# Macaron block: regrouped probability-weighting matmuls on TensorE, moved `y_bank` reads on ScalarE, and a new spread of the row-max units over the steps

A Trainium2 kernel in raw Bass, reviewed for correctness before it was run.

## The reference

~~~python
import numpy as np
import jax
import jax.numpy as jnp
def _softmax(x, axis=-1):
    return jax.nn.softmax(x, axis=axis)
def _gelu(x):
    return jax.nn.gelu(x, approximate=True)
def _silu(x):
    return jax.nn.silu(x)
def _sigmoid(x):
    return jax.nn.sigmoid(x)
def _layernorm(x, axis=-1, eps=1e-05):
    m = jnp.mean(x, axis=axis, keepdims=True)
    v = jnp.var(x, axis=axis, keepdims=True)
    return (x - m) / jnp.sqrt(v + eps)
def _scatter_add(tgt, idx, src, axis=0):
    return tgt.at[idx].add(src)
def _segment_sum(src, seg, n):
    return jax.ops.segment_sum(src, seg, n)
kernel_name = 'mk_macaron_d1_jaxref_r8_867f2d'
def setup_inputs(seed: int=0):
    np.random.seed(seed)
    _w = jnp.asarray
    def _L0_attn_setup():
        import jax, jax.numpy as jnp
        import numpy as np
        B, L, D = (2, 256, 128)
        H, HD = (16, 64)
        LD = 32
        key = jax.random.key(seed)
        ks = jax.random.split(key, 6)
        s = lambda fan_in: 1.0 / np.sqrt(fan_in)
        x_bld = jax.random.normal(ks[0], (B, L, D), dtype=jnp.float32)
        Wq = jax.random.normal(ks[1], (D, H, HD), dtype=jnp.float32) * s(D)
        Wkv_down = jax.random.normal(ks[2], (D, LD), dtype=jnp.float32) * s(D)
        Wk_up = jax.random.normal(ks[3], (LD, H, HD), dtype=jnp.float32) * s(LD)
        Wv_up = jax.random.normal(ks[4], (LD, H, HD), dtype=jnp.float32) * s(LD)
        Wout = jax.random.normal(ks[5], (H, HD, D), dtype=jnp.float32) * s(H * HD)
        return {'x_bld': x_bld, 'Wq': Wq, 'Wkv_down': Wkv_down, 'Wk_up': Wk_up, 'Wv_up': Wv_up, 'Wout': Wout}
    _L0_attn_in = _L0_attn_setup()
    def _L0_ffn_setup():
        import jax, jax.numpy as jnp
        import numpy as np
        INT4_QMAX = 7.0
        def simulate_quantize_int4(w):
            scale = jnp.max(jnp.abs(w)) / INT4_QMAX
            q = jnp.clip(jnp.round(w / scale), -8.0, 7.0)
            return q * scale
        key = jax.random.key(seed)
        k_x, k_w, k_bias, k_a, k_b = jax.random.split(key, 5)
        d_in, features, rank = (128, 128, 16)
        x = jax.random.normal(k_x, (4, 1024, d_in), dtype=jnp.float32)
        kernel = jax.random.normal(k_w, (d_in, features), dtype=jnp.float32)
        bias = jax.random.normal(k_bias, (features,), dtype=jnp.float32)
        a = jax.random.normal(k_a, (d_in, rank), dtype=jnp.float32) * (1.0 / np.sqrt(d_in))
        b = jax.random.normal(k_b, (rank, features), dtype=jnp.float32) * 0.01
        return {'x': x, 'kernel': kernel, 'bias': bias, 'a': a, 'b': b}
    _L0_ffn_in = _L0_ffn_setup()
    _d = {'L0_attn_x_bld': _L0_attn_in['x_bld'], 'L0_attn_Wq': _L0_attn_in['Wq'], 'L0_attn_Wkv_down': _L0_attn_in['Wkv_down'], 'L0_attn_Wk_up': _L0_attn_in['Wk_up'], 'L0_attn_Wv_up': _L0_attn_in['Wv_up'], 'L0_attn_Wout': _L0_attn_in['Wout'], 'L0_ffn_kernel': _L0_ffn_in['kernel'], 'L0_ffn_bias': _L0_ffn_in['bias'], 'L0_ffn_a': _L0_ffn_in['a'], 'L0_ffn_b': _L0_ffn_in['b']}
    _x0 = _d['L0_attn_x_bld']
    _d['L0_attn_x_bld'] = jax.random.normal(jax.random.fold_in(jax.random.key(seed), 1), (16, 512, 128), dtype=_x0.dtype)
    del _x0
    return _d
def reference(L0_attn_x_bld, L0_attn_Wq, L0_attn_Wkv_down, L0_attn_Wk_up, L0_attn_Wv_up, L0_attn_Wout, L0_ffn_kernel, L0_ffn_bias, L0_ffn_a, L0_ffn_b):
    def _L0_attn_ref(x_bld, Wq, Wkv_down, Wk_up, Wv_up, Wout):
        import jax, jax.numpy as jnp
        import numpy as np
        B, L, D = (2, 256, 128)
        H, HD = (16, 64)
        LD = 32
        q_blhd = jnp.einsum('bld,dhk->blhk', x_bld, Wq)
        latent_bll = jnp.einsum('bld,dc->blc', x_bld, Wkv_down)
        k_blhd = jnp.einsum('blc,chk->blhk', latent_bll, Wk_up)
        v_blhd = jnp.einsum('blc,chk->blhk', latent_bll, Wv_up)
        attn = jnp.einsum('bqhd,bkhd->bhqk', q_blhd, k_blhd) / jnp.sqrt(jnp.asarray(HD, dtype=x_bld.dtype))
        l = x_bld.shape[1]
        mask = (jnp.arange(l)[None, :] <= jnp.arange(l)[:, None])[None, None]
        neg_inf = jnp.finfo(attn.dtype).min
        attn = jax.nn.softmax(jnp.where(mask, attn, neg_inf), axis=-1)
        y_blhd = jnp.einsum('bhqk,bkhd->bqhd', attn, v_blhd)
        return jnp.einsum('bqhd,hdo->bqo', y_blhd, Wout)
    def _L0_ffn_ref(x, kernel, bias, a, b):
        import jax, jax.numpy as jnp
        import numpy as np
        INT4_QMAX = 7.0
        def simulate_quantize_int4(w):
            scale = jnp.max(jnp.abs(w)) / INT4_QMAX
            q = jnp.clip(jnp.round(w / scale), -8.0, 7.0)
            return q * scale
        w = simulate_quantize_int4(kernel)
        y = jnp.einsum('bsd,df->bsf', x, w) + bias
        lora = jnp.einsum('bsr,rf->bsf', jnp.einsum('bsd,dr->bsr', x, a), b)
        return y + lora
    x = L0_attn_x_bld
    x = x + 0.5 * _L0_ffn_ref(_layernorm(x, axis=-1), L0_ffn_kernel, L0_ffn_bias, L0_ffn_a, L0_ffn_b)
    x = x + _L0_attn_ref(_layernorm(x, axis=-1), L0_attn_Wq, L0_attn_Wkv_down, L0_attn_Wk_up, L0_attn_Wv_up, L0_attn_Wout)
    x = x + 0.5 * _L0_ffn_ref(_layernorm(x, axis=-1), L0_ffn_kernel, L0_ffn_bias, L0_ffn_a, L0_ffn_b)
    return x
_drawn_inputs = setup_inputs
def setup_inputs(seed=0):
    import zlib
    import numpy as np
    out = dict(_drawn_inputs(seed))
    spreads = {}
    factors = {'L0_ffn_a': 8.0, 'L0_ffn_b': 8.0}
    for name, (base, spread) in spreads.items():
        noise = np.random.default_rng([zlib.crc32(name.encode()), seed]).standard_normal(out[name].shape)
        drawn = base * np.exp(spread * noise) if base else spread * noise
        out[name] = jnp.asarray(drawn.astype(out[name].dtype))
    for name, factor in factors.items():
        out[name] = (out[name] * factor).astype(out[name].dtype)
    return out
~~~

## The kernel before

This version passed the check below.

Parts that the change does not touch are left out, as marked.

~~~python
from contextlib import ExitStack
import concourse.bass as bass
from concourse import mybir
F32 = mybir.dt.float32
F32R = mybir.dt.float32r
ALU = mybir.AluOpType
ACT = mybir.ActivationFunctionType
AX = mybir.AxisListType
P = 128
B, L, D = 16, 512, 128
H, HD, LD = 16, 64, 32
RANK = 16
TT = L // P
HG = P // LD
G = H // HG
EPS = 1e-5
QMAX = 7.0
MASKED = -3.0e38
ROUND = 1.5 * 2.0 ** 23
KS = 3 * LD
KM = KS + 1
F_UNITS = 9
HALF = H // 2
RING = 3
MAX_TILES = HALF * TT
A_DELAY = 6
A_ORDER = ([(0, i) for i in range(MAX_TILES)] + [(1, i) for i in range(A_DELAY)] + [(0, None)]
           + [(1, i) for i in range(A_DELAY, MAX_TILES)] + [(1, None)])
A_UNITS = len(A_ORDER)
A_TURNS = A_UNITS // RING
MAX_T = [A_ORDER.index((half, None)) for half in range(2)]
T_UNITS = 3
STEPS = G * TT
SHARED = [L // (L - P * j) for j in range(TT)]
SHARED = [n - n % 2 if n > 1 else 1 for n in SHARED]
GROUP_SCORES = sum(HG // n for n in SHARED)
SCORES = G * GROUP_SCORES
DMA = 16
Q_DMAS = 3 * HG
def wait_batch(eng, sem, t, off, per, k):
    if isinstance(t, int):
        if t * per + off * per + k > 0:
            eng.wait_ge(sem, t * per + off * per + k)
    else:
        eng.wait_ge(sem, t * per + (off * per + k))
def nth(par):
    return DMA // 2, DMA - DMA // 2 * par
A_SHARE = [0, 4, 3, 2, 2, 3, 6, 7, 4, 5, 5, 6, 5, 4, 5, 4]
assert sum(A_SHARE) == A_UNITS - 1 and len(A_SHARE) == STEPS
def units_of(s):
    first = sum(A_SHARE[:s])
    return list(range(first, first + A_SHARE[s]))
def score_unit(s, e):
    g, j = divmod(s, TT)
    return g * GROUP_SCORES + sum(HG // n for n in SHARED[:j]) + e // SHARED[j]
FRONT_AT = [1, 2, 5, 6, 8, 9, 11, 13, 14]
TAIL_AT = [7, 10, 12]
LAG = 2
BUFS = 4
def macaron_block(nc, x, wq, wkv_down, wk_up, wv_up, wout, ffn_w, ffn_bias, ffn_a, ffn_b, out):
    ctx = ExitStack()
    with ctx:
        def sb(name, shape, dt=F32):
            return ctx.enter_context(nc.sbuf_tensor(name, shape, dt))
        def sem(name):
            return ctx.enter_context(nc.semaphore(name))
        x_tiles = x.rearrange("b (i p) d -> b p i d", p=P)
        out_tiles = out.rearrange("b (i p) d -> b p i d", p=P)
        wq_in = sb("wq_in", [P, H * HD])
        wk_in = sb("wk_in", [LD, H * HD])
        wv_in = sb("wv_in", [LD, H * HD])
        wout_in = sb("wout_in", [P, H // 2, D])
        wkv3 = sb("wkv3", [P, 3, LD])
        ffn_in = sb("ffn_in", [P, D])
        a_in = sb("a_in", [P, RANK])
        b_in = sb("b_in", [RANK, D])
        half_bias = sb("half_bias", [P, D])
        identity = sb("identity", [P, P])
        ones = sb("ones", [P, P])
        neg_half = sb("neg_half", [P, TT])
        group_ones = sb("group_ones", [P, G, LD])
        corner = sb("corner", [P, L])
        wq_t = sb("wq_t", [P, H // 2, D])
        wk_t = sb("wk_t", [P, H // 2, LD])
        wv_t = sb("wv_t", [P, H // 2, LD])
        a_t = sb("a_t", [RANK, P])
        w_query = sb("w_query", [P, H // 2, 2, LD])
        w_out = sb("w_out", [P, G, D])
        w_ffn = sb("w_ffn", [P, D])
        absmax = sb("absmax", [P, 4])
        quant = sb("quant", [P, 2, D])
        x_in = sb("x_in", [P, 2, TT, D])
        xb = sb("xb", [P, TT, D])
        x1 = sb("x1", [P, 2, TT, D])
        x1_back = sb("x1_back", [P, TT, D])
        x2 = sb("x2", [P, TT, D])
        x2b = sb("x2b", [P, TT, D])
        x3 = sb("x3", [P, TT, D])
        f_stats = sb("f_stats", [P, 2, TT, 6])
        f_mv = sb("f_mv", [P, 2, TT, 2])
        f_var = sb("f_var", [P, 2, TT])
        f_rstd = sb("f_rstd", [P, 2, TT])
        f_shift = sb("f_shift", [P, 2, TT])
        t_stats = sb("t_stats", [P, TT, 6])
        t_mv = sb("t_mv", [P, TT, 2])
# ... lines 106 to 126 left out
        banks = [ctx.enter_context(nc.psum_tensor(f"bank{i}", [P, L], F32)) for i in range(8)]
# ... lines 128 to 155 left out
        exp_done = sem("exp_done")
        p_ready = sem("p_ready")
        pv_done = sem("pv_done")
        y_full = sem("y_full")
        y_free = sem("y_free")
# ... lines 161 to 172 left out
        waits_passed = sem("waits_passed")
        def wait_batch_alone(eng, sem, t, off, per, k):
            wait_batch(eng, sem, t, off, per, k)
            eng.sem_inc(waits_passed, 1)
        def stages(t):
            known = isinstance(t, int)
            return [not known or 0 <= t + off < B for off in (0, 1, 2, -1)]
        def is_first(t):
            return isinstance(t, int) and t == -2
        def front_bank(t, u):
            own = (score0, score1, y_bank, den_bank)
            return own[u - 3] if is_first(t) and 3 <= u < 3 + G else aux
        LOOP_FROM, LOOP_TO = 2, B - 4
        def rounds(eng, one_round):
# ... lines 187 to 195 left out
        def _(sp):
# ... lines 197 to 210 left out
            def one_round(t, par):
                attend, top, prep, end = stages(t)
                def place_max(half):
                    wait_batch_alone(sp, a_free[MAX_T[half] % RING], t, 1 - half, A_TURNS, MAX_T[half] // RING + 1)
                    dst = q_stack[(1 + half + par) % 2][KS:KM, half * HALF:(half + 1) * HALF, :]
                    sp.dma_start(dst.rearrange("o h (i q) -> o (h i) q", q=P).bitcast(F32),
                                 max_t[half][:].bitcast(F32)).then_inc(max_landed[half], DMA)
                if attend:
                    place_max(1)
                if top:
                    wait_batch_alone(sp, f_free, t, 1, F_UNITS, 9)
                    wait_batch_alone(sp, pv_done, t, -1, STEPS, STEPS)
                    sp.dma_start(lat[1 - par][:], lat_staged[:]).then_inc(lat_landed, DMA)
                if end:
                    wait_batch_alone(sp, x1_saved[1 - par], t, -1, *nth(1 - par))
                    wait_batch_alone(sp, t_free, t, -2, T_UNITS, 1)
# ... lines 227 to 245 left out
                if top:
                    place_max(0)
                if end:
                    wait_batch_alone(sp, t_free, t, -1, T_UNITS, 3)
                    sp.dma_start(out_tiles[t - 1], x3[:]).then_inc(out_stored, DMA)
# ... lines 251 to 260 left out
        def _(pool):
# ... lines 262 to 275 left out
            def one_round(t, par):
                attend, top, prep, end = stages(t)
                def scale_and_bias(moments, per, off, mv, var, rstd, shift, chain, links, done):
                    wait_batch_alone(pool, moments, t, off, per, per)
                    nc.gpsimd.tensor_scalar(var, mv[:, :, 1], EPS, None, ALU.add).then_inc(chain, 1)
                    nc.gpsimd.tensor_scalar(shift[:, 0], mv[:, :, 0], -1.0, None, ALU.mult).then_inc(chain, 1)
                    wait_batch(pool, chain, t, off, links, links - 1)
                    nc.gpsimd.tensor_tensor(rstd, var, neg_half[:], ALU.pow).then_inc(chain, 1)
                    wait_batch(pool, chain, t, off, links, links)
                    nc.gpsimd.tensor_tensor(shift[:, 1], shift[:, 0], rstd, ALU.mult).then_inc(done, 1)
                def scale_y(g):
# ... lines 287 to 289 left out
                    nc.gpsimd.tensor_tensor(y_norm[:, g, :], y_sb[:, g, :], y_norm[:, g, :], ALU.mult).then_inc(y_normed, 1)
                for s in range(STEPS):
                    if prep and s == 0:
                        wait_batch_alone(pool, f_moments, t, 2, 2, 1)
# ... lines 294 to 299 left out
                    if prep and s == FRONT_AT[1] + 2:
                        wait_batch(pool, f_normed, t, 1, 2, 2)
                        scale_and_bias(f_moments, 2, 2, f_mv[:, 1], f_var[:, 1], f_rstd[:, 1], f_shift,
                                       f_pool, 4, f_rstd_made)
                    if end and s == LAG + 3:
                        scale_y(0)
                        scale_y(1)
                    if end and s == LAG + 4:
                        scale_y(2)
                        scale_y(3)
                    if end and s == TAIL_AT[0] + 2:
                        wait_batch(pool, t_normed, t, -2, 1, 1)
                        scale_and_bias(t_moments, 1, -1, t_mv, t_var[:], t_rstd[:], t_shift, t_pool, 3, t_rstd_made)
                    if attend:
                        n = min(P, L)
                        wait_batch_alone(pool, exp_done, t, 0, SCORES, score_unit(s, HG - 1) + 1)
                        diag = probs[s % BUFS][:, :, 0:n]
                        nc.gpsimd.affine_select(out=diag, in_=diag, compare_op=ALU.is_ge, fill=0.0, base=0,
                                                pattern=[[0, HG], [1, n]], channel_multiplier=-1).then_inc(p_ready, 1)
                    if end and s == TAIL_AT[1]:
                        wait_batch(pool, t_free, t, -1, T_UNITS, 1)
                        nc.gpsimd.tensor_tensor(x2b[:], x2[:], half_bias[:, None, :].broadcast_to([P, TT, D]),
                                                ALU.add).then_inc(x2b_made, 1)
            rounds(pool, one_round)
        @block.scalar
        def _(act):
            def one_round(t, par):
                attend, top, prep, end = stages(t)
                def read_max(half):
                    v = MAX_T[half]
                    wait_batch(act, a_full, t, 1 - half, A_UNITS, v + 1)
                    wait_batch(act, max_landed[half], t, 1 - half, DMA, 0)
                    nc.scalar.activation(max_t[half][:], ring[v % RING][0:MAX_TILES, 0:P], ACT.Copy,
                                         scale=-1.0).then_inc(a_free[v % RING], 1)
                def exp(s, e):
                    n, heads = L - P * (s % TT), SHARED[s % TT]
                    if e % heads:
                        return
                    u = score_unit(s, e)
                    wait_batch(act, s_full, t, 0, SCORES, u + 1)
                    if e == 0:
                        wait_batch(act, pv_done, t, 0, STEPS, s - BUFS + 1)
                    nc.scalar.activation(probs[s % BUFS][:, e:e + heads, 0:n],
                                         scores[u % 2][:, 0:heads * n].rearrange("p (e q) -> p e q", e=heads),
                                         ACT.Exp).then_inc(exp_done, 1)
                def read_y(off, g):
                    wait_batch(act, y_full, t, off, G, g + 1)
                    wait_batch(act, y_normed, t, off - 1, G, g + 1)
                    nc.scalar.activation(y_sb[:, g, :], y_bank[:], ACT.Copy).then_inc(y_free, 1)
                def normalise(dst, src, rstd, shift, tiles):
                    for i in tiles:
                        last = nc.scalar.activation(dst[:, i, :], src[:, i, :], ACT.Identity, bias=shift[:, 1, i:i + 1],
                                                    scale=rstd[:, i:i + 1])
                    return last
                for s in range(STEPS):
                    if attend:
                        exp(s, 0)
                    if prep and s == FRONT_AT[2]:
                        wait_batch(act, f_full, t, 2, F_UNITS, 1)
                        wait_batch(act, f_rstd_made, t, 2, 2, 2)
                        normalise(xn, x1[:, par], f_rstd[:, 1], f_shift, range(TT // 2))
                    if end and s == TAIL_AT[1]:
                        wait_batch(act, t_rstd_made, t, -1, 1, 1)
                        normalise(xn3, x2, t_rstd, t_shift, range(TT // 2))
                    if s == LAG and end:
                        wait_batch(act, pv_done, t, -1, STEPS, STEPS)
                        nc.scalar.activation(den[:], den_bank[:], ACT.Copy).then_inc(den_free, 1)
                    if s == 1 and attend:
                        read_max(1)
                    if top and s and MAX_T[0] in units_of(s - 1):
                        read_max(0)
                    if attend:
                        exp(s, 1)
                    if end and s - 1 == TAIL_AT[1]:
                        wait_batch(act, t_full, t, -1, T_UNITS, 2)
                        nc.scalar.activation(xn3_t[:], aux[:], ACT.Copy).then_inc(t_free, 1)
                    if prep and s - 1 in FRONT_AT:
                        u = FRONT_AT.index(s - 1)
                        wait_batch(act, f_full, t, 2, F_UNITS, u + 1)
                        if u in (0, 2):
                            nc.scalar.activation(xn_t[:], front_bank(t, u)[:], ACT.Copy).then_inc(f_free, 1)
                        elif 3 <= u < 3 + G:
                            wait_batch(act, q_stacked[(u - 3) // 2], t, 2, Q_DMAS * DMA, 0)
                            nc.scalar.activation(q_high[:, u - 3, :], front_bank(t, u)[:], ACT.Copy).then_inc(qh_made, 1)
                        elif u == 3 + G:
                            wait_batch(act, keys_landed, t, 2, DMA, 0)
                            nc.scalar.activation(keys_staged[:], front_bank(t, u)[0:KS, :], ACT.Copy).then_inc(kh_made, 1)
                        elif u == 4 + G:
                            wait_batch(act, lat_landed, t, 2, DMA, 0)
                            nc.scalar.activation(lat_staged[:].rearrange("p i c -> p (i c)"), front_bank(t, u)[:, 0:TT * LD],
                                                 ACT.Copy).then_inc(f_free, 1)
                    if prep and s == FRONT_AT[2]:
                        normalise(xn, x1[:, par], f_rstd[:, 1], f_shift, range(TT // 2, TT)).then_inc(f_normed, 1)
                    if end and s == TAIL_AT[1]:
                        normalise(xn3, x2, t_rstd, t_shift, range(TT // 2, TT)).then_inc(t_normed, 1)
                    if attend:
                        exp(s, 2)
                    if s == LAG - 1 and end:
                        read_y(-1, G - 1)
                    if s >= LAG and (s - LAG + 1) % TT == 0 and attend:
                        read_y(0, (s - LAG) // TT)
                    if attend:
                        exp(s, 3)
            rounds(act, one_round)
        @block.tensor
        def _(pe):
            pe.wait_ge(ffn_loaded, 4 * DMA)
            pe.wait_ge(const_made, 9 + G)
            nc.tensor.transpose(score0[0:RANK, 0:P], a_in[:], identity[:])
            pe.wait_ge(w_dve, 2)
            nc.tensor.transpose(score1[0:1, 0:P], absmax[:, 0:1], identity[:]).then_inc(w_pe, 1)
            pe.wait_ge(w_loaded, 7 * DMA)
            for j in range(H // 2):
                nc.tensor.transpose(ring[j // 4][:, (j % 4) * P:(j % 4 + 1) * P], wq_in[:, j * P:(j + 1) * P], identity[:])
                nc.tensor.transpose(ring[2][:, j * LD:(j + 1) * LD], wk_in[:, j * P:(j + 1) * P], identity[0:LD, 0:LD])
                last = nc.tensor.transpose(aux[:, j * LD:(j + 1) * LD], wv_in[:, j * P:(j + 1) * P], identity[0:LD, 0:LD])
            last.then_inc(w_pe, 1)
            pe.wait_ge(w_dve, 3)
            nc.tensor.matmul(score0[:, 0:D], a_t[:], b_in[:], start=True, stop=True)
            nc.tensor.matmul(score1[:, 0:1], ones[0:1, :], absmax[0:1, 2:3], start=True, stop=True).then_inc(w_pe, 1)
            pe.wait_ge(w_dve, 4)
            for odd, (q_bank, o_bank) in enumerate(((ring[0], y_bank), (ring[1], den_bank))):
                rows = slice(odd * HD, (odd + 1) * HD)
                for j in range(H // 2):
                    e, g = (2 * j + odd) % HG, (2 * j + odd) // HG
                    nc.tensor.matmul(q_bank[:, j * LD:(j + 1) * LD], wq_t[rows, j, :], wk_t[rows, j, :],
                                     start=True, stop=True)
                    last = nc.tensor.matmul(o_bank[e * LD:(e + 1) * LD, g * D:(g + 1) * D], wv_t[rows, j, :],
                                            wout_in[rows, j, :], start=True, stop=True)
            last.then_inc(w_pe, 1)
            pe.wait_ge(w_dve, 5)
            def one_round(t, par):
                attend, top, prep, end = stages(t)
                def score(s, e):
                    g, j = divmod(s, TT)
                    n, heads = L - P * j, SHARED[j]
                    if e % heads:
                        return
                    u = score_unit(s, e)
                    if e == 0 and j == 0 and g % 2 == 0:
                        wait_batch(pe, max_landed[g // 2], t, 0, DMA, DMA)
                    wait_batch(pe, exp_done, t, 0, SCORES, u - 1)
                    for i in range(heads):
                        last = nc.tensor.matmul(scores[u % 2][:, i * n:(i + 1) * n], keys[par][:, j * P:(j + 1) * P],
                                                q_stack[par][:, g * HG + e + i, j * P:L], start=True, stop=True)
                    last.then_inc(s_full, 1)
                def weigh_latents(off, s):
                    g, j = divmod(s, TT)
                    wait_batch(pe, p_ready, t, off, STEPS, s + 1)
                    if s == 0:
                        wait_batch(pe, lat_landed, t, off, DMA, DMA)
                    if j == 0:
                        wait_batch(pe, y_free, t, off, G, g)
                    for e in range(HG):
                        last = nc.tensor.matmul(y_bank[e * LD:(e + 1) * LD, j * P:L], lat[(par + off) % 2][:, j, :],
                                         probs[s % BUFS][:, e, 0:L - P * j], start=(j == 0), stop=(j == TT - 1))
                    if j == TT - 1:
                        last.then_inc(y_full, 1)
                def weigh_ones(off, s):
                    g, j = divmod(s, TT)
                    if s == 0:
                        wait_batch(pe, den_free, t, off, 1, 0)
                    for e in range(HG):
                        last = nc.tensor.matmul(den_bank[e * LD:(e + 1) * LD, j * P:L], group_ones[:, g, :],
                                                probs[s % BUFS][:, e, 0:L - P * j], start=(s == 0), stop=(s == STEPS - 1))
                    last.then_inc(pv_done, 1)
                def max_unit(v):
                    half, i = A_ORDER[v]
                    off, bank = 1, ring[v % RING]
                    if v == MAX_T[1]:
                        off = 0
                    wait_batch(pe, a_free[v % RING], t, off, A_TURNS, v // RING)
                    if i is None:
                        for w in (v - 1, v - 2) if half else ():
                            wait_batch(pe, a_free[w % RING], t, off, A_TURNS, w // RING + 1)
                        nc.tensor.transpose(bank[0:MAX_TILES, 0:P], maxima[:, half * MAX_TILES:(half + 1) * MAX_TILES],
                                            identity[:]).then_inc(a_full, 1)
                        return
                    if i == 0:
                        wait_batch(pe, q_stacked[half], t, 1, Q_DMAS * DMA, Q_DMAS * DMA)
                        if half == 0:
                            wait_batch(pe, keys_landed, t, 1, DMA, DMA)
                    h, j = half * HALF + i // TT, i % TT
                    nc.tensor.matmul(bank[:, 0:P * (j + 1)], q_stack[1 - par][0:KS, h, j * P:(j + 1) * P],
                                     keys[1 - par][0:KS, 0:P * (j + 1)], start=True, stop=True).then_inc(a_full, 1)
                def front_unit(u):
                    bank = front_bank(t, u)
                    if is_first(t) and 3 <= u <= 3 + G:
                        pe.wait_ge(w_dve, 6)
                        pe.wait_ge(f_free, 3)
                    else:
                        wait_batch(pe, f_free, t, 2, F_UNITS, u)
                    turns = sum(s <= FRONT_AT[u] for s in TAIL_AT)
                    if end:
                        wait_batch(pe, t_free, t, -1, T_UNITS, turns)
                    if u in (0, 2):
                        wait_batch(pe, f_normed, t, 2, 2, 1 + u // 2)
                        for i in range(TT):
                            last = nc.tensor.transpose(bank[:, i * P:(i + 1) * P], xn[:, i, :], identity[:])
                    elif u == 1:
                        for i in range(TT):
                            last = nc.tensor.matmul(bank[:, i * D:(i + 1) * D], xn_t[:, i * P:(i + 1) * P], w_ffn[:],
                                                    start=True, stop=True)
                    elif u < 7:
                        w = w_query[:, 2 * (u - 3):2 * (u - 2)].rearrange("p j e c -> p (j e c)")
                        last = nc.tensor.matmul(bank[:], w, xn_t[:], start=True, stop=True)
                    elif u == 7:
                        last = nc.tensor.matmul(bank[0:KS, :], wkv3[:].rearrange("p r c -> p (r c)"), xn_t[:],
                                                start=True, stop=True)
                    else:
                        for i in range(TT):
                            last = nc.tensor.matmul(bank[:, i * LD:(i + 1) * LD], xn_t[:, i * P:(i + 1) * P],
                                                    wkv3[:, 0, :], start=True, stop=True)
                    last.then_inc(f_full, 1)
                def tail_waits(u):
                    wait_batch(pe, t_free, t, -1, T_UNITS, u)
                    if prep:
                        turns = sum(s < TAIL_AT[u] for s in FRONT_AT)
                        wait_batch(pe, f_free, t, 2, F_UNITS, turns)
                    elif u == 0:
                        pe.wait_ge(f_free, F_UNITS * B)
                def project_out(i):
                    if i == 0:
                        tail_waits(0)
                        wait_batch(pe, y_normed, t, -1, G, G)
                    for g in range(G):
                        last = nc.tensor.matmul(aux[:, i * D:(i + 1) * D], y_norm[:, g, i * P:(i + 1) * P],
                                                w_out[:, g, :], start=(g == 0), stop=(g == G - 1))
                    if i == TT - 1:
                        last.then_inc(t_full, 1)
                def tail_unit(u):
                    tail_waits(u)
                    if u == 1:
                        wait_batch(pe, t_normed, t, -1, 1, 1)
                        for i in range(TT):
                            last = nc.tensor.transpose(aux[:, i * P:(i + 1) * P], xn3[:, i, :], identity[:])
                    else:
                        for i in range(TT):
                            last = nc.tensor.matmul(aux[:, i * D:(i + 1) * D], xn3_t[:, i * P:(i + 1) * P], w_ffn[:],
                                                    start=True, stop=True)
                    last.then_inc(t_full, 1)
                for s in range(STEPS):
                    tiles = units_of(s) if top else []
                    slots = 6 + (TT if s == TAIL_AT[0] else 0)
                    def max_units(slot):
                        for n, v in enumerate(tiles):
                            if n * slots // len(tiles) == slot:
                                max_unit(v)
                    off, back = (0, s - LAG) if s >= LAG else (-1, s - LAG + STEPS)
                    weigh = attend if s >= LAG else end
                    if attend:
                        score(s, 0)
                    max_units(0)
                    if attend:
                        score(s, 1)
                    max_units(1)
                    if weigh:
                        weigh_latents(off, back)
                        weigh_ones(off, back)
                    max_units(2)
                    if attend:
                        score(s, 2)
                    max_units(3)
                    max_units(4)
                    if attend:
                        score(s, 3)
                        if s == 0:
                            max_unit(MAX_T[1])
                    max_units(5)
                    if end and s in TAIL_AT[1:]:
                        tail_unit(TAIL_AT.index(s))
                    if s == TAIL_AT[0]:
                        for i in range(TT):
                            if end:
                                project_out(i)
                            max_units(6 + i)
                    if prep and s in FRONT_AT:
                        front_unit(FRONT_AT.index(s))
            rounds(pe, one_round)
        @block.vector
        def _(dve):
            nc.vector.memset(keys[0][KS:KM, :].bitcast(F32), 1.0).then_inc(const_made, 1)
            nc.vector.memset(keys[1][KS:KM, :].bitcast(F32), 1.0).then_inc(const_made, 1)
            dve.wait_ge(ffn_loaded, 4 * DMA)
            nc.vector.tensor_scalar(half_bias[:], half_bias[:], 0.5, None, ALU.mult).then_inc(w_dve, 1)
            nc.vector.tensor_reduce(absmax[:, 0:1], ffn_in[:], AX.X, ALU.max, apply_absolute_value=True).then_inc(w_dve, 1)
            dve.wait_ge(x_loaded[0], DMA)
            for i in range(TT):
                last = nc.vector.bn_stats(f_stats[:, 0, i, :], x_in[:, 0, i, :])
            last.then_inc(f_dve, 1)
            dve.wait_ge(f_dve, 1)
            for i in range(TT):
                last = nc.vector.bn_aggr(f_mv[:, 0, i, :], f_stats[:, 0, i, :])
            last.then_inc(f_moments, 1)
            chain = [0]
            def link(ins):
                chain[0] += 1
                ins.then_inc(w_chain, 1)
                dve.wait_ge(w_chain, chain[0])
            dve.wait_ge(w_pe, 1)
            nc.vector.tensor_copy(a_t[:], score0[0:RANK, 0:P])
            link(nc.vector.tensor_reduce(absmax[0:1, 1:2], score1[0:1, 0:P], AX.X, ALU.max))
            nc.vector.tensor_scalar(absmax[0:1, 2:3], absmax[0:1, 1:2], 1.0 / QMAX, None, ALU.mult).then_inc(w_dve, 1)
            dve.wait_ge(w_pe, 2)
            for i in range(2):
                nc.vector.tensor_copy(wq_t[:, i * 4:(i + 1) * 4, :].rearrange("p j d -> p (j d)"), ring[i][:])
            nc.vector.tensor_copy(wk_t[:].rearrange("p j c -> p (j c)"), ring[2][:, 0:H // 2 * LD])
            nc.vector.tensor_copy(wv_t[:].rearrange("p j c -> p (j c)"), aux[:, 0:H // 2 * LD]).then_inc(w_dve, 1)
            dve.wait_ge(w_pe, 3)
            link(nc.vector.tensor_copy(absmax[:, 3:4], score1[:, 0:1]))
            link(nc.vector.reciprocal(absmax[:, 1:2], absmax[:, 3:4]))
            link(nc.vector.tensor_scalar(quant[:, 0], ffn_in[:], absmax[:, 1:2], ROUND, ALU.mult, ALU.add))
            link(nc.vector.tensor_scalar(quant[:, 1], quant[:, 0], -ROUND, QMAX, ALU.add, ALU.min))
            link(nc.vector.tensor_scalar(quant[:, 0], quant[:, 1], -QMAX - 1.0, absmax[:, 3:4], ALU.max, ALU.mult))
            link(nc.vector.tensor_tensor(quant[:, 1], score0[:, 0:D], quant[:, 0], ALU.add))
            nc.vector.tensor_scalar(w_ffn[:], quant[:, 1], 0.5, None, ALU.mult).then_inc(w_dve, 1)
            dve.wait_ge(f_rstd_made, 1)
            for i in range(TT):
                last = nc.vector.tensor_scalar(xn[:, i, :], x_in[:, 0, i, :], f_mv[:, 0, i, 0:1], f_rstd[:, 0, i:i + 1],
                                               ALU.subtract, ALU.mult)
            last.then_inc(f_normed, 1)
            dve.wait_ge(w_pe, 4)
            for odd, (q_bank, o_bank) in enumerate(((ring[0], y_bank), (ring[1], den_bank))):
                last = nc.vector.tensor_scalar(w_query[:, :, odd, :],
                                               q_bank[:, 0:H // 2 * LD].rearrange("p (j c) -> p j c", c=LD),
                                               HD ** -0.5, None, ALU.mult)
                for e in (odd, odd + 2):
# ... lines 627 to 629 left out
            def one_round(t, par):
                attend, top, prep, end = stages(t)
                def statistics(src, stats, chain):
                    for i in range(TT):
                        last = nc.vector.bn_stats(stats[:, i, :], src[:, i, :])
                    last.then_inc(chain, 1)
                def moments(stats, mv, chain, per, k, off, done):
                    wait_batch_alone(dve, chain, t, off, per, k)
                    for i in range(TT):
                        last = nc.vector.bn_aggr(mv[:, i, :], stats[:, i, :])
# ... lines 640 to 656 left out
                def spread(g):
                    if g == 0:
                        wait_batch_alone(dve, den_made, t, -1, TT + G, TT)
                    nc.vector.stream_shuffle(y_norm[:, g, :], den_inv[:], [g] * LD).then_inc(den_made, 1)
                for s in range(STEPS):
                    tiles = units_of(s) if top else []
                    for v in tiles[:1]:
                        max_unit(v)
# ... lines 665 to 675 left out
                    if prep and s == FRONT_AT[1] + 1:
# ... lines 677 to 679 left out
                        nc.vector.tensor_tensor(x1[:, par].rearrange("p i d -> p (i d)"), aux[:],
                                                xb[:].rearrange("p i d -> p (i d)"), ALU.add).then_inc(f_free, 1)
                    if end:
                        if s == LAG:
                            invert(0)
                        elif s == LAG + 2:
                            invert(3)
                        elif s == LAG + 3:
                            spread(2)
                        elif s == TAIL_AT[0] + 1:
                            wait_batch(dve, t_full, t, -1, T_UNITS, 1)
                            wait_batch(dve, x1_loaded, t, -1, DMA, DMA)
                            nc.vector.tensor_tensor(x2[:].rearrange("p i d -> p (i d)"), aux[:],
                                                    x1_back[:].rearrange("p i d -> p (i d)"), ALU.add).then_inc(t_free, 1)
                        elif s == TAIL_AT[2] + 1:
                            wait_batch(dve, t_full, t, -1, T_UNITS, 3)
                            wait_batch(dve, x2b_made, t, -1, 1, 1)
# ... lines 697 to 711 left out
                    if prep and s == FRONT_AT[1] + 1:
                        wait_batch(dve, f_free, t, 2, F_UNITS, 2)
                        statistics(x1[:, par], f_stats[:, 1], f_dve)
                    if end and s == TAIL_AT[0] + 1:
                        wait_batch(dve, t_free, t, -1, T_UNITS, 1)
                        statistics(x2, t_stats, t_dve)
                    if end and s == LAG + 2:
                        spread(0)
                    if end and s == LAG + 3:
                        spread(3)
                    for v in tiles[2:3]:
                        max_unit(v)
                    if prep and s == FRONT_AT[1] + 1:
                        moments(f_stats[:, 1], f_mv[:, 1], f_dve, 2, 2, 2, f_moments)
                    if end and s == TAIL_AT[0] + 1:
                        moments(t_stats, t_mv, t_dve, 1, 1, -1, t_moments)
                    if end and s == LAG:
                        invert(1)
                    if end and s == LAG + 2:
                        spread(1)
                    for v in tiles[3:4]:
                        max_unit(v)
                    if end and s == LAG + 1:
                        invert(2)
                    for v in tiles[4:]:
                        max_unit(v)
            rounds(dve, one_round)
_INS = ['L0_attn_x_bld', 'L0_attn_Wq', 'L0_attn_Wkv_down', 'L0_attn_Wk_up', 'L0_attn_Wv_up', 'L0_attn_Wout',
        'L0_ffn_kernel', 'L0_ffn_bias', 'L0_ffn_a', 'L0_ffn_b']
_OUTS = [((16, 512, 128), 'float32')]
def kernel(**inputs):
# ... lines 743 to 748 left out
    for name in _INS:
        a = _np.ascontiguousarray(inputs[name])
        arrays[f"in_{name}_dram"] = a
        args.append(nc.dram_tensor(f"in_{name}_dram", a.shape, _mybir.dt.from_np(a.dtype), kind="ExternalInput").ap())
    for i, (shape, dtype) in enumerate(_OUTS):
        dt = _mybir.dt.from_np(_np.dtype(dtype))
        args.append(nc.dram_tensor(f"out_{i}_dram", shape, dt, kind="ExternalOutput").ap())
# ... lines 756 to 760 left out
~~~

## The change

The change batches the matmuls that weigh latents and ones. Steps are weighed in pairs or turns at every second step, so that consecutive matmuls share a stationary operand more often. `pv_done` moves to whichever of the two accumulations comes last for a step, and ScalarE reads `y_bank` at steps 2, 6, 10 and 14 to match. `A_SHARE` is redrawn so that, from step 4 on, steps with weighing take more max units and steps without weighing take fewer.

~~~diff
--- before.py
+++ after.py
@@ -44,9 +44,9 @@
     else:
         eng.wait_ge(sem, t * per + (off * per + k))
 def nth(par):
     return DMA // 2, DMA - DMA // 2 * par
-A_SHARE = [0, 4, 3, 2, 2, 3, 6, 7, 4, 5, 5, 6, 5, 4, 5, 4]
+A_SHARE = [0, 4, 4, 4, 5, 3, 5, 3, 6, 3, 6, 4, 6, 4, 5, 3]
 assert sum(A_SHARE) == A_UNITS - 1 and len(A_SHARE) == STEPS
 def units_of(s):
     first = sum(A_SHARE[:s])
     return list(range(first, first + A_SHARE[s]))
@@ -363,8 +363,11 @@
                         normalise(xn3, x2, t_rstd, t_shift, range(TT // 2))
                     if s == LAG and end:
                         wait_batch(act, pv_done, t, -1, STEPS, STEPS)
                         nc.scalar.activation(den[:], den_bank[:], ACT.Copy).then_inc(den_free, 1)
+                        read_y(-1, G - 1)
+                    if s >= TT + 2 and s % TT == 2 and attend:
+                        read_y(0, (s - TT) // TT)
                     if s == 1 and attend:
                         read_max(1)
                     if top and s and MAX_T[0] in units_of(s - 1):
                         read_max(0)
@@ -393,12 +396,8 @@
                     if end and s == TAIL_AT[1]:
                         normalise(xn3, x2, t_rstd, t_shift, range(TT // 2, TT)).then_inc(t_normed, 1)
                     if attend:
                         exp(s, 2)
-                    if s == LAG - 1 and end:
-                        read_y(-1, G - 1)
-                    if s >= LAG and (s - LAG + 1) % TT == 0 and attend:
-                        read_y(0, (s - LAG) // TT)
                     if attend:
                         exp(s, 3)
             rounds(act, one_round)
         @block.tensor
@@ -454,16 +453,20 @@
                         last = nc.tensor.matmul(y_bank[e * LD:(e + 1) * LD, j * P:L], lat[(par + off) % 2][:, j, :],
                                          probs[s % BUFS][:, e, 0:L - P * j], start=(j == 0), stop=(j == TT - 1))
                     if j == TT - 1:
                         last.then_inc(y_full, 1)
+                    elif j == 0:
+                        last.then_inc(pv_done, 1)
                 def weigh_ones(off, s):
                     g, j = divmod(s, TT)
+                    wait_batch(pe, p_ready, t, off, STEPS, s + 1)
                     if s == 0:
                         wait_batch(pe, den_free, t, off, 1, 0)
                     for e in range(HG):
                         last = nc.tensor.matmul(den_bank[e * LD:(e + 1) * LD, j * P:L], group_ones[:, g, :],
                                                 probs[s % BUFS][:, e, 0:L - P * j], start=(s == 0), stop=(s == STEPS - 1))
-                    last.then_inc(pv_done, 1)
+                    if j:
+                        last.then_inc(pv_done, 1)
                 def max_unit(v):
                     half, i = A_ORDER[v]
                     off, bank = 1, ring[v % RING]
                     if v == MAX_T[1]:
@@ -537,26 +540,40 @@
                         for i in range(TT):
                             last = nc.tensor.matmul(aux[:, i * D:(i + 1) * D], xn3_t[:, i * P:(i + 1) * P], w_ffn[:],
                                                     start=True, stop=True)
                     last.then_inc(t_full, 1)
+                def weigh_pair(off, s):
+                    weigh_latents(off, s)
+                    weigh_latents(off, s + 1)
+                    weigh_ones(off, s)
+                    weigh_ones(off, s + 1)
+                def weigh_turn(s):
+                    weigh_latents(0, s)
+                    weigh_ones(0, s)
+                    weigh_ones(0, s + 1)
+                    weigh_latents(0, s + 1)
                 for s in range(STEPS):
                     tiles = units_of(s) if top else []
                     slots = 6 + (TT if s == TAIL_AT[0] else 0)
                     def max_units(slot):
                         for n, v in enumerate(tiles):
                             if n * slots // len(tiles) == slot:
                                 max_unit(v)
-                    off, back = (0, s - LAG) if s >= LAG else (-1, s - LAG + STEPS)
-                    weigh = attend if s >= LAG else end
+                    if s == LAG and end:
+                        weigh_latents(-1, STEPS - 1)
+                        weigh_ones(-1, STEPS - 1)
                     if attend:
                         score(s, 0)
                     max_units(0)
                     if attend:
                         score(s, 1)
                     max_units(1)
-                    if weigh:
-                        weigh_latents(off, back)
-                        weigh_ones(off, back)
+                    if s == 0 and end:
+                        weigh_pair(-1, STEPS - 3)
+                    elif s >= 4 and s % TT == 0 and attend:
+                        weigh_pair(0, s - 3)
+                    elif s >= 4 and s % TT == 2 and attend:
+                        weigh_turn(s - 3)
                     max_units(2)
                     if attend:
                         score(s, 2)
                     max_units(3)
@@ -565,8 +582,11 @@
                         score(s, 3)
                         if s == 0:
                             max_unit(MAX_T[1])
                     max_units(5)
+                    if s == LAG and attend:
+                        weigh_ones(0, 0)
+                        weigh_latents(0, 0)
                     if end and s in TAIL_AT[1:]:
                         tail_unit(TAIL_AT.index(s))
                     if s == TAIL_AT[0]:
                         for i in range(TT):
~~~

## The check

The check is the build for the chip, then a run in the instruction-level simulator with its race detector on. The run must end, and the outputs must be finite and agree with the reference within bounds. The ways it can end:

A. it passes
B. a data race: two accesses to the same memory (SBUF, PSUM or DRAM) that nothing orders, a PSUM bank conflict among them
C. a semaphore race: a wait that different increments can meet, or an increment or clear that is not ordered with a wait and can change what the wait sees
D. deadlock or hang: instructions wait on each other for ever, whether the build finds the cycle, the simulator stops, or the run times out
E. NaN or inf turns up in an output or on the way
F. wrong values: finite, but they differ from the reference by more than the check allows
G. a read of memory that was never written or still holds another tile's data, or an access out of bounds
H. the build refuses the kernel: no space, an operand or instruction that the hardware rules do not allow, or a check of the builder such as low-precision accumulation
I. the chip stops the program with an error

## The review, before the run

**Weighing order and `pv_done`.** Per batch the PE order is ones0, lat0; lat1, lat2, ones1, ones2; lat3, ones3, ones4, lat4; and so on, with 13 and 14 at the next round's step 0 and 15 at its step 2. `pv_done` rises in `weigh_latents` when j is 0 and in `weigh_ones` otherwise. That is one increment per step, always after both uses of that step and in step order, so 16 per batch.

**`probs` reuse.** `exp(s, 0)` waits for `s - BUFS + 1`.
- exp 4 needs step 0, weighed at the end of PE step 2.
- exp 5 and 6 need steps 1 and 2, weighed at PE step 4.
- exp 7 and 8 need steps 3 and 4, weighed at PE step 6.
- The next batch's exp 0 needs step 12 (PE step 14), exp 1 needs step 13 (step 0), and exp 3 needs step 15 (start of step 2).

All of these come early enough.

**`y_bank`.** `weigh_turn(3)` ends with latents(4), which waits `y_free`. ScalarE's `read_y(0, 0)` stands after `exp(6, 0)` and, of the weighings, needs only latents(3), already issued. The start flag at j = 0 comes after that read. Safe.

**`den_bank`.** ones15 opens step 2, ScalarE copies the bank after `exp(2, 0)`, and ones0 waits `den_free` at the end of step 2. The start flag falls on step 0, which covers all 512 columns in every quadrant. Safe.

**`lat`.** SP waits for all 16 `pv_done` of batch t-1, and the last increment follows latents(15). Safe.

**First and last rounds.** At t = 0 `end` is false. At t = B only the 13/14 pair and step 15 run. Each step is weighed once.

**Ring of three banks and `A_SHARE`.** The new list still sums to 65, so the assertion holds. The first ten entries sum to 37 and entry 10 is 6, so `units_of(10)` is 37 to 42. `MAX_T[0]` is 32 + 6 = 38, so the transposed-maxima unit and the four units after it share one step.

Unit 38 sits in `ring[2]`, and so does unit 41. On PE, unit 41 runs `wait_batch(pe, a_free[v % RING], t, off, A_TURNS, v // RING)`. That asks for 13 releases of `a_free[2]` in this batch: units 2, 5, …, 38. The thirteenth is unit 38's release.

That release comes only from ScalarE's `read_max(0)`. It is guarded by `MAX_T[0] in units_of(s - 1)`, so it runs at ScalarE step 11, after `exp(11, 0)`.

`exp(11, 0)` waits `s_full` for `score(11, 0)`, which PE issues at the start of step 11. With six tiles and six slots, unit 41 falls in `max_units(4)` of PE step 10, before that score. The cycle is:
- PE unit 41 waits for `read_max(0)`.
- ScalarE stands at `exp(11, 0)` in front of `read_max(0)`.
- `exp(11, 0)` waits for `score(11, 0)`, which PE has queued behind unit 41.

At t = 0 the wait value is 22 + 13 = 35, and `a_free[2]` stands at 22 + 12 = 34. SP only waits on this semaphore. A second release of unit 38 by VectorE would break the 22 per batch that `A_TURNS` counts, so nothing else can supply it.

Round t = -1 gets through because `attend` is false and no exp stands in front of `read_max(0)`. Round 0 is the first with both `attend` and `top`.

The old list gave step 10 units 36 to 40. Unit 41 was then the first unit of step 11, in slot 0 after `score(11, 0)`, so ScalarE could reach the read.

**Other ring waits.** From unit 3 on, the other ring waits in a step need VectorE releases from the same or the previous step; unit 2 needs `read_max(1)`'s. VectorE's visible waits on PE results look back one step. Unit 65 keeps its place at step 0, with `read_max(1)` at step 1.

**Shapes, dtypes, numerics.** Operands are unchanged; only the order of accumulation into separate banks moves.

Least trusted place: `A_SHARE[10] = 6` against `read_max(0)` one step later.

A 3%, B 1%, C 1%, D 93%, E 0.3%, F 0.7%, G 0.4%, H 0.4%, I 0.2%

Forecast: D

## The result

The version deadlocked.

~~~text
DeadlockException: Deadlock detected!
simulate(): machine quiescent with 40 timeline(s) still parked — deadlock:
  core 0 I-1667: parked on SemWait { wait: SyncWait { sync_type: semaphore, id: 131, ant_name: Some("s_full"), wait_mode: sem_ge_imm, wait_value: Some(33), wait_reg: None }, receive_overhead_ns: 4 }
  core 0 I-185: parked on SemWait { wait: SyncWait { sync_type: semaphore, id: 128, ant_name: Some("a_free2"), wait_mode: sem_ge_imm, wait_value: Some(35), wait_reg: None }, receive_overhead_ns: 0 }
  core 0 I-3697: parked on DeviceAcquire { device: Engine { engine: PE, component: WAIT_STAGE }, role: OTHER, parts: DeviceParts { mask: 65535, mode: 0 } }
  core 0 I-3697: parked on SemWait { wait: SyncWait { sync_type: semaphore, id: 128, ant_name: Some("a_free2"), wait_mode: sem_ge_imm, wait_value: Some(35), wait_reg: None }, receive_overhead_ns: 29 }
  core 0 I-3699: parked on DeviceAcquire { device: Engine { engine: PE, component: WAIT_STAGE }, role: OTHER, parts: DeviceParts { mask: 65535, mode: 0 } }
  core 0 I-3701: parked on DeviceAcquire { device: Engine { engine: PE, component: WAIT_STAGE }, role: OTHER, parts: DeviceParts { mask: 65535, mode: 0 } }
  core 0 I-3702: parked on DeviceAcquire { device: Engine { engine: PE, component: WAIT_STAGE }, role: OTHER, parts: DeviceParts { mask: 65535, mode: 0 } }
  core 0 I-3703: parked on DeviceAcquire { device: Engine { engine: PE, component: WAIT_STAGE }, role: OTHER, parts: DeviceParts { mask: 65535, mode: 0 } }
  core 0 I-3704: parked on DeviceAcquire { device: Engine { engine: PE, component: WAIT_STAGE }, role: OTHER, parts: DeviceParts { mask: 65535, mode: 0 } }
  core 0 I-3706: parked on DeviceAcquire { device: Engine { engine: PE, component: WAIT_STAGE }, role: OTHER, parts: DeviceParts { mask: 65535, mode: 0 } }
  core 0 I-3708: parked on DeviceAcquire { device: Engine { engine: PE, component: WAIT_STAGE }, role: OTHER, parts: DeviceParts { mask: 65535, mode: 0 } }
  core 0 I-3722: parked on DeviceAcquire { device: Engine { engine: PE, component: WAIT_STAGE }, role: O
~~~

## The repair

A later version passed the same check. Against the failing version:

~~~diff
--- before.py
+++ after.py
@@ -39,19 +39,19 @@
 Q_DMAS = 3 * HG
 def wait_batch(eng, sem, t, off, per, k):
     if isinstance(t, int):
         if t * per + off * per + k > 0:
             eng.wait_ge(sem, t * per + off * per + k)
     else:
         eng.wait_ge(sem, t * per + (off * per + k))
 def nth(par):
     return DMA // 2, DMA - DMA // 2 * par
-A_SHARE = [0, 4, 4, 4, 5, 3, 5, 3, 6, 3, 6, 4, 6, 4, 5, 3]
+A_SHARE = [0, 4, 4, 4, 5, 4, 5, 4, 6, 4, 5, 3, 5, 4, 5, 3]
 assert sum(A_SHARE) == A_UNITS - 1 and len(A_SHARE) == STEPS
 def units_of(s):
     first = sum(A_SHARE[:s])
     return list(range(first, first + A_SHARE[s]))
 def score_unit(s, e):
     g, j = divmod(s, TT)
     return g * GROUP_SCORES + sum(HG // n for n in SHARED[:j]) + e // SHARED[j]
 FRONT_AT = [1, 2, 5, 6, 8, 9, 11, 13, 14]
 TAIL_AT = [7, 10, 12]
@@ -359,24 +359,24 @@
                         wait_batch(act, f_rstd_made, t, 2, 2, 2)
                         normalise(xn, x1[:, par], f_rstd[:, 1], f_shift, range(TT // 2))
                     if end and s == TAIL_AT[1]:
                         wait_batch(act, t_rstd_made, t, -1, 1, 1)
                         normalise(xn3, x2, t_rstd, t_shift, range(TT // 2))
                     if s == LAG and end:
                         wait_batch(act, pv_done, t, -1, STEPS, STEPS)
                         nc.scalar.activation(den[:], den_bank[:], ACT.Copy).then_inc(den_free, 1)
                         read_y(-1, G - 1)
-                    if s >= TT + 2 and s % TT == 2 and attend:
-                        read_y(0, (s - TT) // TT)
                     if s == 1 and attend:
                         read_max(1)
                     if top and s and MAX_T[0] in units_of(s - 1):
                         read_max(0)
+                    if s >= TT + 2 and s % TT == 2 and attend:
+                        read_y(0, (s - TT) // TT)
                     if attend:
                         exp(s, 1)
                     if end and s - 1 == TAIL_AT[1]:
                         wait_batch(act, t_full, t, -1, T_UNITS, 2)
                         nc.scalar.activation(xn3_t[:], aux[:], ACT.Copy).then_inc(t_free, 1)
                     if prep and s - 1 in FRONT_AT:
                         u = FRONT_AT.index(s - 1)
                         wait_batch(act, f_full, t, 2, F_UNITS, u + 1)
                         if u in (0, 2):
~~~

## Which parts matter

Each of these was run through the same check:

- only the part of the repair at lines 48 to 48 (from `A_SHARE = [0, 4, 4, 4, 5, 3, 5, 3, 6, 3, 6, 4, 6, 4, 5, 3]`) of the failing version: deadlocked, as before
- only the part of the repair at lines 368 to 369 (from `if s >= TT + 2 and s % TT == 2 and attend:`) of the failing version: deadlocked, as before
- only the part of the repair at lines 374 to 374 (from `if attend:`) of the failing version: failed with a data race ("RaceCondition: Single-core race (core 0) / WRITE(y_sb) without proper synchronization with prior op WRITE(y_sb) which is Activation instruction #52, but this WRITE is only synchronized with Activation instructions through #49. / Prior Instruction I-1624 : ACT Activation wait:S[y_full]>=1 out=[dt.float32@y_sb_set:[[2048, 128], [1, 512]]] in=[dt.float32@bank6_set:[[512, 128], [1, 512]], 0, 1, 0] func=ActivationFunctionType.Copy  update:S[y_free]++1")
- the repair without its part at lines 48 to 48 (from `A_SHARE = [0, 4, 4, 4, 5, 3, 5, 3, 6, 3, 6, 4, 6, 4, 5, 3]`) of the failing version: deadlocked, as before
- the repair without its part at lines 368 to 369 (from `if s >= TT + 2 and s % TT == 2 and attend:`) of the failing version: failed with a data race ("RaceCondition: Single-core race (core 0) / WRITE(y_sb) without proper synchronization with prior op WRITE(y_sb) which is Activation instruction #52, but this WRITE is only synchronized with Activation instructions through #49. / Prior Instruction I-1624 : ACT Activation wait:S[y_full]>=1 out=[dt.float32@y_sb_set:[[2048, 128], [1, 512]]] in=[dt.float32@bank6_set:[[512, 128], [1, 512]], 0, 1, 0] func=ActivationFunctionType.Copy  update:S[y_free]++1")
- the repair without its part at lines 374 to 374 (from `if attend:`) of the failing version: deadlocked, as before

## Why

**The fault.** `A_SHARE` decides in which step each max unit but the last, unit 65, runs. In the failing version its first ten entries sum to 37 and `A_SHARE[10]` is 6, so step 10 holds units 37 to 42. `MAX_T[0]` is 38, and units 38 and 41 both use `ring[2]`.

Code order on TensorE is as follows. Step 10 has six units for six slots, so unit 38 falls in `max_units(1)` and unit 41 in `max_units(4)`. `score(11, 0)` comes later, at the start of step 11.

Code order on ScalarE, step 11, is `exp(11, 0)` first, then `read_max(0)`. The guard `if top and s and MAX_T[0] in units_of(s - 1):` puts that read one step after unit 38.

The cycle in round t = 0:
- Unit 41 runs `wait_batch(pe, a_free[v % RING], t, off, A_TURNS, v // RING)`, which is 22 + 13 = 35. The 35th release is `read_max(0)`'s.
- `read_max(0)` stands behind `exp(11, 0)`, which waits `s_full` for `score_unit(11, 0) + 1` = 33.
- The 33rd increment comes from `score(11, 0)`, which stands behind unit 41.

Both numbers are in the message: `s_full` with `wait_value: Some(33)` and `a_free2` with `wait_value: Some(35)`. Among the printed lines, only `exp(11, 0)` in round 0 gives 33, and on TensorE only unit 41 in round 0 gives 35. The other waiter on `a_free2`, I-185, fits SP's `place_max(0)`, whose value is also 22 + 13. It is a bystander.

**The repair.** It has two parts that must go together.

The new `A_SHARE` puts units 36 to 39 in step 9 and 40 to 44 in step 10. `read_max(0)` then falls in ScalarE step 10, behind `exp(10, 0)`. Unit 41 falls in `max_units(1)` of step 10, after `score(10, 0)`, so the first cycle is gone.

A second cycle would replace it. In the failing order, ScalarE step 10 has `read_y(0, 1)` before `read_max(0)`. That read waits for `weigh_latents(0, 7)`, which `weigh_turn(7)` issues on TensorE after `max_units(1)`, hence behind unit 41. Moving `read_y` below `read_max` breaks this cycle.

**What the runs decide.**
- `A_SHARE` alone still deadlocked, which agrees with the second cycle.
- The move without `A_SHARE` deadlocked, which agrees with the first cycle.
- Both together passed. They remove the cyclic order, so this is a cure and not a silenced check.

The other four runs split the move in half and say little about the cause. With the old `read_y` deleted and none added, nothing raises `y_free` for groups 0 to 2, so `weigh_latents(0, 4)` in step 6 has nothing to release it. With both copies present, `y_sb` is written twice, and the race names a prior op that waits `S[y_full]>=1`. That value is `read_y(0, 0)` of round 0, at ScalarE step 6, before step 10 is reached.

**Not part of the fault.** The regrouped weighing and the moved `pv_done` are unchanged by the repair. The position of `read_y` closes no cycle under the failing `A_SHARE`, because there unit 41 comes after `weigh_turn(7)`.

**Not settled.** Full messages for the deadlocked partial runs are not printed, so their cycles are read from the code. VectorE's `max_unit` is left out above. A smaller change, 4 and 6 for entries 10 and 11 of `A_SHARE`, would put unit 41 in slot 0 of step 11, behind `score(11, 0)`, with no `read_y` in that ScalarE step. Not run.

## On a chip

The chip would very likely hang too, since the cycle lies in the program's own semaphore waits and instruction order; no chip run is shown. The Trainium skill's "TensorE: Matmul & The Clock Gate" says ScalarE is strict FIFO and matmuls stay in program order, and its "Debugging Trainium Hangs" lists an unsatisfiable set of waits as a cause of kernel hangs.

## The review in hindsight

The review was right in letter and in cause. The deciding step was to turn the list into unit numbers ("`units_of(10)` is 37 to 42"), notice that 38 and 41 share `ring[2]`, and then place `read_max(0)` against `exp(11, 0)` and `score(11, 0)` in code order. It computed 35 for `a_free[2]`, the value the tool later printed. The 33 for `s_full` it left uncomputed, though `score_unit(11, 0) + 1` gives it.

One narrow gap remains. The `y_bank` paragraph checked `read_y(0, 0)` against the latents it needs, but not where `read_y` stands relative to `read_max` in a ScalarE step. That is harmless under the `A_SHARE` reviewed. The run with only the new `A_SHARE` still deadlocked, and the code puts that down to `read_y(0, 1)` in front of `read_max(0)` in step 10. A remark that the two reads in that order can close a cycle when they share a step and unit 41 precedes the weighing in TensorE's step would have told a fixer that rebalancing the list might not be enough.

## What to carry to other kernels

When a table that spreads work over steps is redrawn, recompute which items land in each step. For every ring slot, find the release the next user needs and the step in which the releasing engine issues it. A release that an engine issues one step later, behind a wait on the first engine's next step, must not be needed within the current step. After moving one wait to break a cycle, check what now stands in front of it on the same engine: here the list change alone still deadlocked, and so did the moved read alone.
